# A change to a kernel

A Trainium2 kernel in raw Bass. Each change is traced through the code before it is run; then its result is given, and at the end why.

## The inputs

From the reference program:

~~~python
kernel_name = 'mk_seq_postln_d2_jaxref_r4_bc5e17'
~~~

The reference program's inputs, by name, type and shape:

~~~text
L0_attn_data: float32 [4, 512, 1024]
L0_attn_weight: float32 [1024, 1024]
L0_attn_mask: int32 [1024, 1024]
L0_ffn_gate_codes: int32 [2752, 1024]
L0_ffn_gate_scales: float32 [2752, 16]
L0_ffn_up_codes: int32 [2752, 1024]
L0_ffn_up_scales: float32 [2752, 16]
L0_ffn_down_codes: int32 [1024, 2752]
L0_ffn_down_scales: float32 [1024, 43]
L1_attn_wq: float32 [1024, 1024]
L1_attn_wk: float32 [1024, 1024]
L1_attn_wv: float32 [1024, 1024]
L1_attn_wo: float32 [1024, 1024]
L1_ffn_W: float32 [1024, 1024]
L1_ffn_b: float32 [1024]
L1_ffn_Wq: float32 [256, 1024]
L1_ffn_Wk: float32 [256, 1024]
L1_ffn_A: float32 [8, 16, 1024]
L1_ffn_Bm: float32 [8, 1024, 16]
~~~

## The kernel

This version passes the check below. Parts that the changes do not touch are left out, as marked.

~~~python
import numpy as np
import concourse.bass as bass
from concourse import mybir
from contextlib import ExitStack
F32 = mybir.dt.float32
F32R = mybir.dt.float32r
I32 = mybir.dt.int32
BF16 = mybir.dt.bfloat16
ALU = mybir.AluOpType
ACT = mybir.ActivationFunctionType
AX = mybir.AxisListType
P = 128
T, D = 2048, 1024
BATCH, SEQ = 4, 512
TILES = T // P
KT = D // P
BANK = 512
BLK = 32
I_FFN = 2752
CH = -(-I_FFN // P)
NF4_BLOCK = 64
HEADS, HD = 32, 32
GROUPS = 8
QK_GROUPS = 4
EXPERTS, DK, RANK = 8, 32, 16
EPS = 1e-5
SLOTS = 2
MASKED = -1e30
HI, LO = 0, 1
PASSES = ((LO, HI), (HI, LO), (HI, HI))
def one(ap):
    return ap.rearrange("a p n -> p (a n)")
class LayerNorm:
    STEPS = 15
    def __init__(self, nc, ctx, tag, sum_ready, seen, base=SLOTS, slots=2, in_place=False):
        sb = lambda name, shape, dt=F32: ctx.enter_context(nc.sbuf_tensor(f"{tag}_{name}", shape, dt))
        sem = lambda name: ctx.enter_context(nc.semaphore(f"{tag}_{name}"))
        self.nc = nc
        self.x = None if in_place else sb("x", [P, slots, D])
        self.stats = sb("stats", [P, slots, 2, 6])
        self.mv = sb("mv", [P, slots, 2])
        self.small = sb("small", [P, slots, 8])
        self.sum_ready, self.base = sum_ready, base
        self.steps = sem("steps")
        self.seen = seen
        self.x_ready = sem("x_ready")
# ... lines 47 to 71 left out
    def scalar(self, act, n, s, r, x_free=None, free_at=0):
        a, sm = self.nc.scalar, self.small[:, s, :]
        act.wait_ge(self.steps, (n + 1) * self.STEPS)
        if x_free is not None:
            act.wait_ge(x_free, free_at)
        a.activation(r if self.x is None else self.x[:, s, :], r, ACT.Identity, bias=sm[:, 4:5], scale=sm[:, 2:3]).then_inc(self.x_ready, 1)
class WeightSplit:
    def __init__(self, nc, ctx, tag, weight, w):
        sem = lambda name: ctx.enter_context(nc.semaphore(f"{tag}_{name}"))
        self.nc, self.weight, self.w = nc, weight, w
        self.raw = ctx.enter_context(nc.sbuf_tensor(f"{tag}_raw", [P, weight.shape[2]], F32))
        self.loaded, self.hi_ready, self.lo_ready = sem("loaded"), sem("hi_ready"), sem("lo_ready")
    def part(self, comp, k):
        return self.w[:, comp, bass.ds(k, 1), :].rearrange("p a n -> p (a n)")
    def sync(self, sp, k, first=False):
        if not first:
            sp.wait_ge(self.lo_ready, k)
        sp.dma_start(self.raw[:], one(self.weight[bass.ds(k, 1)])).then_inc(self.loaded, 16)
    def scalar(self, act, k):
        act.wait_ge(self.loaded, k * 16 + 16)
        self.nc.scalar.copy(self.part(HI, k), self.raw[:]).then_inc(self.hi_ready, 1)
    def vector(self, dve, k):
        dve.wait_ge(self.hi_ready, k + 1)
        self.nc.vector.tensor_tensor(self.part(LO, k), self.raw[:], self.part(HI, k).bitcast(F32),
                                     ALU.subtract).then_inc(self.lo_ready, 1)
def linear_ln(nc, tag, acts, resid, out, seen, weight=None, mask=None, w=None, side=None):
    with ExitStack() as ctx:
        sb = lambda name, shape, dt=F32: ctx.enter_context(nc.sbuf_tensor(f"{tag}_{name}", shape, dt))
        sem = lambda name: ctx.enter_context(nc.semaphore(f"{tag}_{name}"))
# ... lines 101 to 103 left out
        ps = ctx.enter_context(nc.psum_tensor(f"{tag}_ps", [P, 2, D], F32))
# ... lines 105 to 128 left out
        with nc.Block() as block:
# ... lines 130 to 177 left out
            def _(act):
                def split_hi(n, s, loads):
                    act.wait_ge(a_loaded[s], loads * 16)
                    act.wait_ge(y_ready, n + 1)
                    nc.scalar.copy(a[:, s, HI, :], a_raw[:, s, :]).then_inc(a_hi, 1)
                split_hi(0, 0, 1)
                split_hi(1, 1, 1)
                if mask is not None:
                    for k in range(KT):
                        act.wait_ge(w_masked, k + 1)
                        nc.scalar.copy(w[:, HI, k, :], w_raw[:, k % RAW, :]).then_inc(w_hi, 1)
                with act.Fori(0, TILES // 2 - 1) as j:
                    if side is not None:
                        side.scalar(act, j)
                    for s in range(2):
                        split_hi(j * 2 + 2 + s, s, j + 2)
                        ln.scalar(act, j * 2 + s, s, r[:, s, :], stored[s], j * 16 + 16)
                if side is not None:
                    side.scalar(act, KT - 1)
                for s in range(2):
                    ln.scalar(act, TILES - 2 + s, s, r[:, s, :], stored[s], TILES // 2 * 16)
            @block.vector
            def _(dve):
                v = nc.vector
                dve.sem_inc(sum_ready, SLOTS)
# ... lines 203 to 218 left out
                def weight_lo(k):
                    dve.wait_ge(w_hi, k + 1)
                    v.tensor_tensor(w[:, LO, k, :], w_raw[:, k % RAW, :], w[:, HI, k, :].bitcast(F32),
                                    ALU.subtract).then_inc(w_lo, 1)
                def split_lo(n, s):
                    dve.wait_ge(a_hi, n + 1)
                    v.tensor_tensor(a[:, s, LO, :], a_raw[:, s, :], a[:, s, HI, :].bitcast(F32),
                                    ALU.subtract).then_inc(a_lo, 1)
                def finish(n, s, loads):
                    dve.wait_ge(r_loaded[s], loads * 16)
                    dve.wait_ge(y_ready, n + SLOTS + 1)
                    v.tensor_tensor(r[:, s, :], ps[:, s, :], r[:, s, :], ALU.add).then_inc(sum_ready, 1)
# ... lines 231 to 254 left out
            def _(pe):
                pe.sem_inc(y_ready, SLOTS)
# ... lines 257 to 259 left out
                def products(s, h, kt):
                    for wa, wb in PASSES:
                        mm = nc.tensor.matmul(ps[:, s, h * BANK:(h + 1) * BANK], a[:, s, wa, kt * P:(kt + 1) * P],
# ... lines 263 to 266 left out
                def tile(n, s):
                    pe.wait_ge(a_lo, n + 1)
                    pe.wait_ge(sum_ready, n + 1)
                    for h in range(2):
                        for kt in range(KT):
                            mm = products(s, h, kt)
                    mm.then_inc(y_ready, 1)
                if mask is not None:
# ... lines 275 to 278 left out
                    for kt in range(KT):
# ... lines 280 to 282 left out
                        for s in range(2):
                            for h in range(2):
                                mm = products(s, h, kt)
                            if kt == KT - 1:
                                mm.then_inc(y_ready, 1)
# ... lines 288 to 290 left out
                with pe.Fori(1, TILES // 2) as j:
# ... lines 292 to 298 left out
def nf4_lines():
# ... lines 300 to 315 left out
    below.append(line(6, -1, [-NF4[6], np.float32(-1e-3)]))
    x = np.arange(16) - NF4_ZERO
    value = lambda lines: np.max([[np.float32(np.float64(np.float32(a)) * v + np.float64(np.float32(b))) for v in x]
# ... lines 319 to 370 stand in the diff
        above, below = sb("above", [P, D]), sb("below", [P, D])
        w = sb("w", [P, 2, 2, 2, D], F32R)
        act_g = sb("act_g", [P, 2, BANK])
        prod = sb("prod", [P, 2, BANK])
        ps = ctx.enter_context(nc.psum_tensor("up_ps", [P, 2, BATCH, BANK], F32))
# ... lines 376 to 379 left out
        folded = sem("folded")
        w_hi, w_lo = sem("w_hi"), sem("w_lo")
        down_stored = sem("down_stored")
# ... lines 383 to 388 stand in the diff
        LINES = hi_lines + lo_lines
        shifts = sb("shifts", [P, len(LINES)])
        shifts_set = sem("shifts_set")
        places = [above[:], line[:, 0, :], line[:, 1, :], line[:, 2, :],
                  below[:], line[:, 0, :], line[:, 1, :], line[:, 2, :]]
        def load_code(sp, c, m, slot):
            sp.dma_start(code[:, slot, :], one(codes[m][bass.ds(c, 1)])).then_inc(code_loaded[slot], 16)
        def load_scale(sp, c, m, slot):
            for h in range(2):
                dst = scale[64 * h:64 * h + 64, slot, :]
                if m == DOWN:
                    src = scales[m][bass.ds(c, 1), h, :].to_broadcast([64, D])
                    sp.dma_start(dst, src).then_inc(scale_loaded[slot], 16)
                else:
                    src = scales[m][bass.ds(c, 1), h].to_broadcast([64, KT, P])
                    sp.dma_start(dst.rearrange("p (k i) -> p k i", k=KT), src).then_inc(scale_loaded[slot], 16)
        def uses(k, slot):
            return (k - slot) // 2 + 1 if isinstance(k, int) else None
        with nc.Block() as block:
            @block.sync
            def _(sp):
                def after_unit(c, m, slot, k, c2, m2, load=True):
                    if load:
                        sp.wait_ge(line_ready, k * 8 + 8)
                        load_code(sp, c2, m2, slot)
                    if m == DOWN:
                        sp.wait_ge(folded, k * 8 + 8)
                        sp.dma_start(one(down_w[bass.ds(c, 1)]), scale[:, slot, :]).then_inc(down_stored, 16)
# ... lines 417 to 419 left out
                    if load:
                        load_scale(sp, c2, m2, slot)
                def store(c, tb):
                    sp.wait_ge(prod_ready, c * BATCH + tb + 1 + PS_FREE)
                    sp.dma_start(inter[bass.ds(c, 1), tb].rearrange("a p n -> p (a n)"),
                                 prod[:, tb % 2, :]).then_inc(prod_stored[tb % 2], 16)
                def nxt(c, m):
                    return (c + (m + 2) // 3, (m + 2) % 3)
# ... lines 428 to 435 stand in the diff
                            k = (c + 1) * 3 + tb
                            after_unit(c + 1, tb, (odd + 1 + tb) % 2, k, *nxt(c + 1, tb), load=tb < loads)
                        store(c, tb)
                with sp.Fori(0, CH // 2 - 1) as j:
# ... lines 440 to 446 left out
            def _(act):
                def unit(k, slot):
                    act.wait_ge(centered, k + 1)
                    for i, (a, b) in enumerate(LINES):
# ... lines 451 to 454 left out
                        x = code[:, slot, :].bitcast(F32)
                        func = ACT.Relu if i in (0, 4) else ACT.Identity
                        nc.scalar.activation(places[i], x, func, bias=shifts[:, i:i + 1], scale=a).then_inc(line_ready, 1)
                def silu(c, tb):
                    act.wait_ge(gate_ready, c * BATCH + tb + 1)
                    act.wait_ge(prod_ready, c * BATCH + tb - 1 + PS_FREE)
                    nc.scalar.activation(act_g[:, tb % 2, :], ps[:, GATE, tb, :], ACT.Silu).then_inc(silu_ready, 1)
                def chunk(c, odd, units):
                    for tb in range(BATCH):
                        if tb < 3 and units:
                            unit((c + 1) * 3 + tb, (odd + 1 + tb) % 2)
                        silu(c, tb)
# ... lines 467 to 472 stand in the diff
                chunk(CH - 2, 0, True)
                chunk(CH - 1, 1, False)
            @block.vector
            def _(dve):
# ... lines 477 to 479 left out
                dve.sem_inc(prod_ready, PS_FREE)
                for s in range(2):
                    dve.sem_inc(prod_stored[s], 16)
                def center(k, slot, loads):
                    dve.wait_ge(code_loaded[slot], loads * 16)
                    v.tensor_scalar(code[:, slot, :].bitcast(F32), code[:, slot, :], float(NF4_ZERO), None,
                                    ALU.subtract).then_inc(centered, 1)
                def fold(k, slot, loads):
# ... lines 488 to 495 left out
                    v.tensor_tensor(above[:], above[:], below[:], ALU.subtract).then_inc(folded, 1)
                    dve.wait_ge(folded, k * 8 + 7)
                    dve.wait_ge(scale_loaded[slot], loads * 32)
                    v.tensor_tensor(scale[:, slot, :], above[:], scale[:, slot, :], ALU.mult).then_inc(folded, 1)
                def split(c, m, slot, odd, k):
                    dve.wait_ge(folded, k * 8 + 8)
                    dve.wait_ge(up_ready, c * BATCH + W_FREE - BATCH)
                    v.tensor_copy(w[:, odd, m, HI, :], scale[:, slot, :]).then_inc(w_hi, 1)
                    dve.wait_ge(w_hi, c * 2 + m + 1)
                    v.tensor_tensor(w[:, odd, m, LO, :], scale[:, slot, :], w[:, odd, m, HI, :].bitcast(F32),
                                    ALU.subtract).then_inc(w_lo, 1)
                def unit(c, m, odd, slot, k, loads, next_loads, more=True):
                    fold(k, slot, loads)
                    if more:
                        center(k + 1, 1 - slot, next_loads)
                    if m != DOWN:
                        split(c, m, slot, odd, k)
                def product(c, tb, stores):
                    s = tb % 2
                    dve.wait_ge(silu_ready, c * BATCH + tb + 1)
                    dve.wait_ge(up_ready, c * BATCH + tb + 1 + W_FREE)
                    dve.wait_ge(prod_stored[s], stores * 16)
                    v.tensor_tensor(prod[:, s, :], act_g[:, s, :], ps[:, UP, tb, :], ALU.mult).then_inc(prod_ready, 1)
# ... lines 519 to 524 stand in the diff
                            rest = 3 * odd + 3 + tb
                            unit(c + 1, tb, 1 - odd, rest % 2, half * 6 + rest, half * 3 + rest // 2 + 1,
                                 half * 3 + (rest + 1) // 2 + 1,
                                 more=not (isinstance(c, int) and c == CH - 2 and tb == 2))
                        product(c, tb, half * 4 + 2 * odd + tb // 2 + 1)
                with dve.Fori(0, CH // 2 - 1) as j:
# ... lines 531 to 535 left out
            def _(pe):
                pe.sem_inc(up_ready, W_FREE)
                def chunk(c, odd):
                    pe.wait_ge(w_lo, c * 2 + 2)
                    for tb in range(BATCH):
                        pe.wait_ge(prod_ready, c * BATCH + tb + 1)
                        for m, ready in ((GATE, gate_ready), (UP, up_ready)):
                            for kt in range(KT):
                                for wa, wb in PASSES:
                                    mm = nc.tensor.matmul(ps[:, m, tb, :], w[:, odd, m, wa, kt * P:(kt + 1) * P],
                                                          xT[:, wb, kt, tb * BANK:(tb + 1) * BANK],
# ... lines 547 to 552 stand in the diff
def ffn_down(nc, inter, weight, resid, out, seen):
    with ExitStack() as ctx:
        sb = lambda name, shape, dt=F32: ctx.enter_context(nc.sbuf_tensor(f"down_{name}", shape, dt))
        sem = lambda name: ctx.enter_context(nc.semaphore(f"down_{name}"))
# ... lines 557 to 561 left out
        ps = ctx.enter_context(nc.psum_tensor("down_ps", [P, 4, D], F32))
# ... lines 563 to 574 left out
        def over_k(eng, step, first):
            for k in range(HEAD):
                step(k, k % 2, k // 2, first)
            with eng.Fori(HEAD // 2, CH // 2) as j:
                for s in range(2):
                    step(j * 2 + s, s, j, first)
        with nc.Block() as block:
            @block.sync
            def _(sp):
                def block_of(tb, first):
                    def step(k, s, pair, first):
                        if first:
                            if not (isinstance(k, int) and k < 2):
                                sp.wait_ge(w_lo, k - 1)
                            sp.dma_start(w_raw[:, s, :], one(weight[bass.ds(k, 1)])).then_inc(w_loaded[s], 16)
                        if not (first and isinstance(k, int) and k < 2):
                            sp.wait_ge(a_lo, tb * CH + k - 1)
                        sp.dma_start(a_raw[:, s, :], inter[bass.ds(k, 1), bass.ds(tb, 1)].rearrange("a b p n -> p (a b n)")
# ... lines 593 to 595 left out
                        if isinstance(k, int) and RESID_AT <= k < RESID_AT + 4:
# ... lines 597 to 599 left out
                            sp.dma_start(r[:, t, :], one(resid[bass.ds(tb * 4 + t, 1)])).then_inc(r_loaded[t], 16)
                    over_k(sp, step, first)
                def store(tb, t):
                    sp.wait_ge(ln.x_ready, tb * 4 + t + 1)
                    sp.dma_start(one(out[bass.ds(tb * 4 + t, 1)]), r[:, t, :]).then_inc(stored[t], 16)
# ... lines 605 to 612 left out
            def _(act):
                def block_of(tb, first):
                    def step(k, s, pair, first):
                        if first:
                            act.wait_ge(w_loaded[s], pair * 16 + 16)
                            nc.scalar.copy(w[:, HI, bass.ds(k, 1), :].rearrange("p a n -> p (a n)"), w_raw[:, s, :]).then_inc(w_hi, 1)
                        act.wait_ge(a_loaded[s], (tb * (CH // 2) + pair) * 16 + 16)
                        act.wait_ge(used, tb * CH + k + 1)
                        nc.scalar.copy(a[:, s, HI, :], a_raw[:, s, :]).then_inc(a_hi, 1)
                        if isinstance(k, int) and not first and NORM_AT <= k < NORM_AT + 4:
                            ln.scalar(act, tb * 4 - 4 + k - NORM_AT, k - NORM_AT, r[:, k - NORM_AT, :])
                    over_k(act, step, first)
                block_of(0, True)
                with act.Fori(1, BATCH) as tb:
                    block_of(tb, False)
                for t in range(4):
                    ln.scalar(act, (BATCH - 1) * 4 + t, t, r[:, t, :])
            @block.vector
            def _(dve):
                def add(n, t, loads):
                    dve.wait_ge(r_loaded[t], loads * 16)
                    dve.wait_ge(y_ready, n + 1)
                    nc.vector.tensor_tensor(r[:, t, :], ps[:, t, :], r[:, t, :], ALU.add).then_inc(sum_ready, 1)
                def block_of(tb, first):
                    def step(k, s, pair, first):
                        if first:
# ... lines 639 to 641 left out
                            nc.vector.tensor_tensor(lo, w_raw[:, s, :], hi, ALU.subtract).then_inc(w_lo, 1)
                        dve.wait_ge(a_hi, tb * CH + k + 1)
                        nc.vector.tensor_tensor(a[:, s, LO, :], a_raw[:, s, :], a[:, s, HI, :].bitcast(F32),
                                                ALU.subtract).then_inc(a_lo, 1)
# ... lines 646 to 652 left out
                dve.sem_inc(sum_ready, 4)
                block_of(0, True)
                with dve.Fori(1, BATCH) as tb:
# ... lines 656 to 661 left out
            def _(pe):
                pe.sem_inc(used, SLOTS)
                def products(tb, k, s, start, last, first):
# ... lines 665 to 667 left out
                    for t in range(4):
                        if start:
                            pe.wait_ge(sum_ready, tb * 4 + t + 1)
                        for h in range(2):
                            for wa, wb in PASSES:
                                rhs = w[:, wb, bass.ds(k, 1), h * BANK:(h + 1) * BANK].rearrange("p a n -> p (a n)")
                                mm = nc.tensor.matmul(ps[:, t, h * BANK:(h + 1) * BANK], a[:, s, wa, t * P:(t + 1) * P], rhs,
                                                      start=(start and (wa, wb) == PASSES[0]),
                                                      stop=(last and (wa, wb) == PASSES[-1]))
                        if last and t < 3:
                            mm.then_inc(y_ready, 1)
                    if last:
                        mm.then_inc(y_ready, 1)
                        pe.wait_ge(y_ready, tb * 4 + 4)
                        pe.sem_inc(used, 1)
                    else:
                        mm.then_inc(used, 1)
                def block_of(tb, first):
                    products(tb, 0, 0, True, False, first)
                    products(tb, 1, 1, False, False, first)
                    with pe.Fori(1, CH // 2 - 1) as j:
                        products(tb, j * 2, 0, False, False, first)
                        products(tb, j * 2 + 1, 1, False, False, first)
                    products(tb, CH - 2, 0, False, False, first)
                    products(tb, CH - 1, 1, False, True, first)
# ... lines 693 to 699 stand in the diff
        sem = lambda name: ctx.enter_context(nc.semaphore(f"qk_{name}"))
        w_raw = sb("w_raw", [P, KT * 2 * P])
        w = sb("w", [P, 2, 2, KT, 2, P], F32R)
        table = sb("table", [P, 2, 2, SEQ])
# ... lines 704 to 709 stand in the diff
        turned = sem("turned")
        out_hi, out_lo = sem("out_hi"), sem("out_lo")
        stored = [sem(f"stored{s}") for s in range(2)]
        W_FREE = 2 * BATCH
        PS_FREE = 2 * 6
        T_FREE = 2
        with nc.Block() as block:
# ... lines 717 to 722 stand in the diff
                        sp.wait_ge(w_lo, u + 1)
                        sp.dma_start(w_raw[:], one(weight[bass.ds(u + 1, 1)])).then_inc(w_loaded, 16)
                    for b in range(BATCH):
                        n, s = u * BATCH + b, b % 2
                        sp.wait_ge(out_lo, n * 2 + 2 + T_FREE)
                        for comp in range(2):
                            for ab in range(2):
                                sp.dma_start(out[bass.ds(u, 1), b, :, comp, ab].rearrange("a h j n -> (a h) j n"),
                                             o[:, s, comp, ab, :].bitcast(F32)).then_inc(stored[s], 16)
                with sp.Fori(0, UNITS - 1) as u:
                    unit(u)
                unit(UNITS - 1, last=True)
                for s in range(2):
                    sp.wait_ge(stored[s], (UNITS * BATCH // 2 + 1) * 64)
            @block.scalar
            def _(act):
                def split_hi(u, s):
                    act.wait_ge(w_loaded, u * 16 + 16)
                    act.wait_ge(y_ready, u * BATCH + BATCH)
                    nc.scalar.copy(w[:, s, HI].rearrange("p k a i -> p (k a i)"), w_raw[:]).then_inc(w_hi, 1)
                def outputs(u, b, stores):
                    n, s = u * BATCH + b, b % 2
                    for ab in range(2):
                        act.wait_ge(turned, n * 6 + 3 + 3 * ab + PS_FREE)
                        if ab == 0:
                            act.wait_ge(stored[s], stores * 64)
                        nc.scalar.copy(o[:, s, HI, ab, :], t[:, 2 * ab, :]).then_inc(out_hi, 1)
                def unit(u, s, more=True):
                    for b in range(BATCH):
                        outputs(u, b, u * 2 + b // 2 + 1)
# ... lines 753 to 758 stand in the diff
                unit(UNITS - 2, 0)
                unit(UNITS - 1, 1, more=False)
            @block.vector
            def _(dve):
                v = nc.vector
                def split_lo(u, s):
                    dve.wait_ge(w_hi, u + 1)
                    v.tensor_tensor(w[:, s, LO].rearrange("p k a i -> p (k a i)"), w_raw[:],
                                    w[:, s, HI].rearrange("p k a i -> p (k a i)").bitcast(F32),
                                    ALU.subtract).then_inc(w_lo, 1)
                def rotate(u, b, m):
                    n, s = u * BATCH + b, b % 2
                    dve.wait_ge(y_ready, n + 1 + W_FREE)
                    for ab in range(2):
                        dve.wait_ge(out_lo, n * 2 + ab - 1 + T_FREE)
                        v.tensor_tensor(t[:, 2 * ab, :], ps[:, s, 0, :], table[:, m, ab, :], ALU.mult).then_inc(turned, 1)
                        v.tensor_tensor(t[:, 2 * ab + 1, :], ps[:, s, 1, :], table[:, m, 1 - ab, :], ALU.mult).then_inc(turned, 1)
                        dve.wait_ge(turned, n * 6 + 3 * ab + 2 + PS_FREE)
                        v.tensor_tensor(t[:, 2 * ab, :], t[:, 2 * ab, :], t[:, 2 * ab + 1, :],
                                        ALU.add if ab else ALU.subtract).then_inc(turned, 1)
                    for ab in range(2):
                        dve.wait_ge(out_hi, n * 2 + ab + 1)
                        v.tensor_tensor(o[:, s, LO, ab, :], t[:, 2 * ab, :], o[:, s, HI, ab, :].bitcast(F32),
                                        ALU.subtract).then_inc(out_lo, 1)
                for s in range(2):
# ... lines 784 to 796 stand in the diff
                with dve.Fori(QK_GROUPS // 2, UNITS // 2 - 1) as j:
                    unit(j * 2, 0, 1)
                    unit(j * 2 + 1, 1, 1)
                unit(UNITS - 2, 0, 1)
                unit(UNITS - 1, 1, 1, more=False)
# ... lines 802 to 807 stand in the diff
                        pe.wait_ge(w_lo, u + 1)
                        for b in range(BATCH):
                            n, s = u * BATCH + b, b % 2
                            pe.wait_ge(turned, n * 6 + 6)
                            for ab in range(2):
                                for kt in range(KT):
                                    for wa, wb in PASSES:
                                        mm = nc.tensor.matmul(ps[:, s, ab, :], w[:, slot, wa, kt, ab, :],
                                                              xT[:, wb, kt, b * BANK:(b + 1) * BANK],
                                                              start=(kt == 0 and (wa, wb) == PASSES[0]),
                                                              stop=(kt == KT - 1 and (wa, wb) == PASSES[-1]))
                            mm.then_inc(y_ready, 1)
def project_v(nc, xT, weight, out):
    with ExitStack() as ctx:
        sb = lambda name, shape, dt=F32: ctx.enter_context(nc.sbuf_tensor(f"v_{name}", shape, dt))
        sem = lambda name: ctx.enter_context(nc.semaphore(f"v_{name}"))
# ... lines 824 to 826 left out
        ps = ctx.enter_context(nc.psum_tensor("v_ps", [P, TILES // 2, BANK], F32))
# ... lines 828 to 833 left out
        with nc.Block() as block:
            @block.sync
            def _(sp):
                for half in range(2):
                    for kt in range(0, KT, 2):
                        if half:
                            sp.wait_ge(w_lo, kt + 2)
                        sp.dma_start(w_raw[:, kt:kt + 2, :].rearrange("p k n -> p (k n)"),
                                     weight[half][:, kt * BANK:(kt + 2) * BANK]).then_inc(w_loaded[kt // 2], 16)
                with sp.Fori(0, 2) as half:
                    for n in range(TILES):
                        sp.wait_ge(taken, half * TILES + n + 1 + PS_FREE)
                        sp.dma_start(out[bass.ds(half * 2, 2), n // 4, n % 4].rearrange("u p c -> p u c"),
                                     o[:, n % 2, :].rearrange("p (u c) -> p u c", u=2)).then_inc(stored[n % 2], 16)
                for s in range(2):
                    sp.wait_ge(stored[s], (TILES + 1) * 16)
            @block.scalar
            def _(act):
                def split_hi(half, kt):
                    act.wait_ge(w_loaded[kt // 2], half * 16 + 16)
                    nc.scalar.copy(w[:, half, HI, kt, :], w_raw[:, kt, :]).then_inc(w_hi, 1)
                for half in range(2):
                    for kt in range(KT):
                        split_hi(half, kt)
                with act.Fori(0, 2) as half:
                    for n in range(TILES):
                        act.wait_ge(y_ready, half * TILES + n + 1)
                        act.wait_ge(stored[n % 2], (half * (TILES // 2) + n // 2 + 1) * 16)
                        nc.scalar.copy(o[:, n % 2, :], ps[:, n % (TILES // 2), :]).then_inc(taken, 1)
            @block.vector
            def _(dve):
                dve.sem_inc(taken, PS_FREE)
                for s in range(2):
                    dve.sem_inc(stored[s], 16)
                for half in range(2):
                    for kt in range(KT):
                        dve.wait_ge(w_hi, half * KT + kt + 1)
                        nc.vector.tensor_tensor(w[:, half, LO, kt, :], w_raw[:, kt, :], w[:, half, HI, kt, :].bitcast(F32),
                                                ALU.subtract).then_inc(w_lo, 1)
            @block.tensor
            def _(pe):
                with pe.Fori(0, 2) as half:
                    for group in range(2):
                        for kt in range(KT):
                            pe.wait_ge(w_lo, half * KT + kt + 1)
                            for t in range(TILES // 2):
                                n = group * (TILES // 2) + t
                                if kt == 0:
                                    pe.wait_ge(taken, half * TILES + n + 1)
                                for wa, wb in PASSES:
                                    rhs = w[:, bass.ds(half, 1), wb, kt, :].rearrange("p a n -> p (a n)")
                                    mm = nc.tensor.matmul(ps[:, t, :], xT[:, wa, kt, n * P:(n + 1) * P], rhs,
                                                          start=(kt == 0 and (wa, wb) == PASSES[0]),
                                                          stop=(kt == KT - 1 and (wa, wb) == PASSES[-1]))
                                if kt == KT - 1:
                                    mm.then_inc(y_ready, 1)
def attention(nc, ident, ident_b, above_b, qk, v, out, side, seen):
# ... lines 891 to 900 left out
    with ExitStack() as ctx:
        sb = lambda name, shape, dt=F32: ctx.enter_context(nc.sbuf_tensor(f"at_{name}", shape, dt))
        sem = lambda name: ctx.enter_context(nc.semaphore(f"at_{name}"))
        qk_sb = sb("qk", [P, 2, 2, 2, SEQ], F32R)
# ... lines 905 to 922 left out
        turned = sem("turned")
# ... lines 924 to 933 left out
        with nc.Block() as block:
            @block.sync
            def _(sp):
                def load_pair(n, p, s):
                    sp.wait_ge(s_ready, (n * 8 + 2 * p - 2) * 3 + S_BASE)
                    for m in range(2):
                        src = qk[m, bass.ds(n, 1), 2 * p:2 * p + 2].rearrange("a h c r t -> (a c) r h t")
                        for rows in range(4):
                            comp = rows % 2 if m == 0 else rows // 2
# ... lines 943 to 979 left out
            def _(pool):
                g = nc.gpsimd
                g.memset(vp[:], 0.0).then_inc(zeros_set, 1)
                pool.wait_ge(zeros_set, 1)
                def spread_v(n, gg):
                    if gg == 0:
                        pool.wait_ge(v_loaded, n * 16 + 16)
                    pool.wait_ge(head_done, n * 8 + gg * 4 - 4 + DONE_BASE)
                    pool.sem_inc(seen, 1)
                    g.tensor_copy(spread(gg), vc[:, :, gg * P:(gg + 1) * P].rearrange(
                        "p k (j d) -> p k j d", j=4)).then_inc(vp_ready, 1)
                with pool.Fori(0, NS) as n:
                    for gg in range(2):
                        spread_v(n, gg)
# ... lines 994 to 1079 left out
            def _(pe):
                def scores(n, hh):
                    i, slot = n * 8 + hh, (hh // 2) % 2
# ... lines 1083 to 1138 left out
        def _(pool):
            nc.gpsimd.memset(ident[:], 0.0).then_inc(filled, 1)
            nc.gpsimd.memset(above[:], 0.0).then_inc(filled, 1)
            pool.wait_ge(filled, 2)
            nc.gpsimd.affine_select(out=ident[:], in_=ident[:], compare_op=ALU.not_equal, fill=1.0, base=0,
                                    pattern=[[-1, P]], channel_multiplier=1).then_inc(shaped, 1)
            nc.gpsimd.affine_select(out=above[:], in_=above[:], compare_op=ALU.is_ge, fill=MASKED, base=0,
                                    pattern=[[-1, P]], channel_multiplier=1).then_inc(shaped, 1)
        @block.vector
        def _(dve):
            dve.wait_ge(shaped, 2)
            nc.vector.tensor_copy(ident_b[:], ident[:]).then_inc(ready, 1)
            nc.vector.tensor_copy(above_b[:], above[:]).then_inc(ready, 1)
        @block.tensor
        def _(pe):
            pe.wait_ge(ready, 2)
def ffn_lora(nc, x, w, bias, lora_b, ident, out, seen):
# ... lines 1156 to 1158 left out
    with ExitStack() as ctx:
        sb = lambda name, shape, dt=F32: ctx.enter_context(nc.sbuf_tensor(f"lora_{name}", shape, dt))
        sem = lambda name: ctx.enter_context(nc.semaphore(f"lora_{name}"))
# ... lines 1162 to 1164 left out
        xn = sb("xn", [P, 2, D])
        xT = sb("xT", [P, 2, 2, KT * P], F32R)
# ... lines 1167 to 1180 left out
        x_loaded = [sem(f"x_loaded{s}") for s in range(2)]
# ... lines 1182 to 1192 left out
        with nc.Block() as block:
# ... lines 1194 to 1216 left out
            def _(pool):
                for s in range(2):
                    pool.sem_inc(stored[s], 16)
                pool.wait_ge(bias_loaded, 16)
                with pool.Fori(0, TILES // 2) as j:
                    for s in range(2):
                        pool.wait_ge(x_loaded[s], j * 16 + 16)
                        pool.wait_ge(stored[s], j * 16 + 16)
                        pool.sem_inc(seen, 1)
                        nc.gpsimd.tensor_tensor(r[:, s, :], xn[:, s, :], bias_sb[:], ALU.add).then_inc(r_ready, 1)
            @block.scalar
            def _(act):
                a = nc.scalar
                act.sem_inc(ln.x_ready, X_BASE)
                def split_x(n, s):
                    act.wait_ge(x_turned, n + 1)
                    a.copy(xT[:, s, HI, :], ps_x[:]).then_inc(x_hi, 1)
                def tile(n, s, more=True):
# ... lines 1235 to 1240 left out
                    a.copy(hT[:, HI, :], ps_h).then_inc(h_hi, 1)
# ... lines 1242 to 1244 left out
                a.copy(b[:, HI, :], b_raw[:]).then_inc(b_hi, 1)
# ... lines 1246 to 1251 left out
            def _(dve):
                v = nc.vector
                dve.sem_inc(sum_ready, SLOTS)
                def split_x(n, s):
                    dve.wait_ge(x_hi, n + 1)
                    v.tensor_tensor(xT[:, s, LO, :], ps_x[:], xT[:, s, HI, :].bitcast(F32), ALU.subtract).then_inc(x_lo, 1)
                def tile(n, s, more=True):
# ... lines 1259 to 1279 left out
                    v.tensor_tensor(hT[:, LO, :], ps_h, hT[:, HI, :].bitcast(F32), ALU.subtract).then_inc(h_lo, 1)
# ... lines 1281 to 1286 left out
                v.tensor_tensor(b[:, LO, :], b_raw[:], b[:, HI, :].bitcast(F32), ALU.subtract).then_inc(b_lo, 1)
# ... lines 1288 to 1293 left out
            def _(pe):
                def transposes(s, loads):
                    pe.wait_ge(x_loaded[s], loads * 16)
# ... lines 1297 to 1299 left out
                def product(into, s, at, width, stop=True):
                    for kt in range(KT):
                        for wa, wb in PASSES:
                            m = nc.tensor.matmul(into, xT[:, s, wa, kt * P:(kt + 1) * P], w[:, wb, kt, at:at + width],
# ... lines 1304 to 1306 left out
                def tile(n, s, loads, more=True):
# ... lines 1308 to 1315 left out
                    nc.tensor.transpose(ps_h, h[:], ident[:]).then_inc(h_turned, 1)
# ... lines 1317 to 1326 left out
                with pe.Fori(0, TILES // 2 - 1) as j:
# ... lines 1328 to 1331 left out
def build(nc, x, x_turned, attn_w, attn_mask, codes, scales, qk_w, v_w, tables, o_w, lora_w, bias, lora_b, out):
    dram = lambda name, *shape: nc.dram_tensor(f"between_{name}", shape, F32, kind="Internal").ap()
    x1, x2, x3 = (dram(f"x{i}", TILES, P, D) for i in (1, 2, 3))
    down_w = dram("down_w", CH, P, D)
    inter = dram("inter", CH, BATCH, P, SEQ)
    qk = dram("qk", 2 * QK_GROUPS, BATCH, 8, 2, 2, HD // 2, SEQ)
    v = dram("v", QK_GROUPS, BATCH, SEQ // P, P, 2 * P)
    heads = dram("heads", QK_GROUPS, TILES, P, 2 * P)
    with ExitStack() as ctx:
        sb = lambda name, dt: ctx.enter_context(nc.sbuf_tensor(name, [P, P], dt))
        ident, above = sb("ident", F32), sb("above", F32)
        ident_b, above_b = sb("ident_b", BF16), sb("above_b", BF16)
# ... lines 1344 to 1356 stand in the diff
            with ExitStack() as beside:
                attention(nc, ident, ident_b, above_b,
                          qk.rearrange("(m u) b h c a j t -> m (u b) h c (a j) t", m=2),
# ... lines 1360 to 1362 left out
            lora_wt = late.enter_context(nc.sbuf_tensor("lora_wt", [P, 2, KT, lora_w.shape[2]], F32R))
            with ExitStack() as beside:
                linear_ln(nc, "l1", heads.rearrange("u n p i -> n p u i"), x2, x3, seen, w=o_wt,
                          side=WeightSplit(nc, beside, "lora_wt", lora_w, lora_wt))
            ffn_lora(nc, x3, lora_wt, bias, lora_b, ident, out, seen)
def kernel(L0_attn_data, L0_attn_weight, L0_attn_mask, L0_ffn_gate_codes, L0_ffn_gate_scales, L0_ffn_up_codes,
# ... lines 1369 to 1379 left out
    put("attn_w", np.asarray(L0_attn_weight).T.reshape(KT, P, D))
    put("attn_mask", np.asarray(L0_attn_mask).T.reshape(KT, P, D))
# ... lines 1382 to 1389 left out
    put("down_codes", np.pad(np.asarray(L0_ffn_down_codes).T, ((0, pad), (0, 0)),
# ... lines 1391 to 1393 left out
    put("down_scales", np.pad(np.asarray(L0_ffn_down_scales).T,
# ... lines 1395 to 1420 left out
~~~

## The check

Each version is built for the chip and then run in the instruction-level simulator with its race detector on. The run must end, and the outputs must be finite and agree with the reference within bounds. A version can fail by a data race, a semaphore race, a deadlock, NaN or inf, wrong values, a read of memory that it has not written, or a refusal by the build. The simulator fills memory that was never written with NaN and refuses most reads of bytes that still belong to an earlier tile.

## Change 1, to the kernel above

~~~diff
--- before.py
+++ after.py
@@ -319,52 +319,57 @@
                                   for a, b in lines] + [np.zeros(16)], axis=0)
     assert np.array_equal(np.float32(value(above)) - np.float32(value(below)), NF4)
     return above, below
-def transpose_tokens(nc, tag, x, xT, ident):
-    with ExitStack() as ctx:
-        sb = lambda name, shape, dt=F32: ctx.enter_context(nc.sbuf_tensor(f"{tag}_{name}", shape, dt))
+class TokenTranspose:
+    PAIRS = TILES // 2
+    def __init__(self, nc, ctx, tag, x, xT, ident, xn, ps):
         sem = lambda name: ctx.enter_context(nc.semaphore(f"{tag}_{name}"))
-        xn = sb("xn", [P, 2, D])
-        ps = ctx.enter_context(nc.psum_tensor(f"{tag}_ps", [P, 2, D], F32))
-        x_loaded = [sem(f"x_loaded{s}") for s in range(2)]
-        turned, hi_ready, lo_ready = sem("turned"), sem("hi_ready"), sem("lo_ready")
-        part = lambda comp, n: xT[:, comp, :, bass.ds(n * P, P)]
-        with nc.Block() as block:
-            @block.sync
-            def _(sp):
-                for s in range(2):
-                    sp.dma_start(xn[:, s, :], x[s]).then_inc(x_loaded[s], 16)
-                with sp.Fori(1, TILES // 2) as j:
-                    for s in range(2):
-                        sp.wait_ge(turned, j * 2 + s - 1)
-                        sp.dma_start(xn[:, s, :], one(x[bass.ds(j * 2 + s, 1)])).then_inc(x_loaded[s], 16)
-            @block.tensor
-            def _(pe):
-                with pe.Fori(0, TILES // 2) as j:
-                    for s in range(2):
-                        pe.wait_ge(x_loaded[s], j * 16 + 16)
-                        pe.wait_ge(lo_ready, j * 2 + s + 1)
-                        for kt in range(KT):
-                            mm = nc.tensor.transpose(ps[:, s, kt * P:(kt + 1) * P], xn[:, s, kt * P:(kt + 1) * P], ident[:])
-                        mm.then_inc(turned, 1)
-            @block.scalar
-            def _(act):
-                with act.Fori(0, TILES // 2) as j:
-                    for s in range(2):
-                        act.wait_ge(turned, j * 2 + s + 1)
-                        nc.scalar.copy(part(HI, j * 2 + s), ps[:, s, :].rearrange("p (k t) -> p k t", k=KT)).then_inc(hi_ready, 1)
-            @block.vector
-            def _(dve):
-                dve.sem_inc(lo_ready, SLOTS)
-                with dve.Fori(0, TILES // 2) as j:
-                    for s in range(2):
-                        dve.wait_ge(hi_ready, j * 2 + s + 1)
-                        nc.vector.tensor_tensor(part(LO, j * 2 + s), ps[:, s, :].rearrange("p (k t) -> p k t", k=KT),
-                                                part(HI, j * 2 + s).bitcast(F32), ALU.subtract).then_inc(lo_ready, 1)
+        self.nc, self.x, self.xT, self.ident, self.xn, self.ps = nc, x, xT, ident, xn, ps
+        self.loaded = [sem(f"x_loaded{s}") for s in range(2)]
+        self.turned, self.hi_ready, self.lo_ready = sem("turned"), sem("hi_ready"), sem("lo_ready")
+    def psum(self, s):
+        return self.ps[s].rearrange("p m (k t) -> p m k t", t=P)
+    def part(self, comp, n):
+        return self.xT[:, comp, :, bass.ds(n * P, P)].rearrange("p (m k) t -> p m k t", m=2)
+    def sync(self, sp, start, end):
+        def load(j, slot):
+            for s in range(2):
+                sp.dma_start(self.xn[2 * slot + s], one(self.x[bass.ds(j * 2 + s, 1)])).then_inc(self.loaded[slot], 16)
+        if start == 0:
+            load(0, 0)
+            load(1, 1)
+        with sp.Fori(max(start // 2, 1), end // 2) as i:
+            for slot in range(2):
+                sp.wait_ge(self.turned, i * 4 + 2 * slot - 2)
+                load(i * 2 + slot, slot)
+    def tensor(self, pe, start, end):
+        with pe.Fori(start // 2, end // 2) as i:
+            for slot in range(2):
+                pe.wait_ge(self.loaded[slot], i * 32 + 32)
+                for s in range(2):
+                    pe.wait_ge(self.lo_ready, i * 4 + 2 * slot + s + 1)
+                    for kt in range(KT):
+                        mm = self.nc.tensor.transpose(self.ps[s][:, kt // 4, kt % 4 * P:(kt % 4 + 1) * P],
+                                                      self.xn[2 * slot + s][:, kt * P:(kt + 1) * P], self.ident[:])
+                    mm.then_inc(self.turned, 1)
+    def scalar(self, act, start, end):
+        with act.Fori(start, end) as j:
+            for s in range(2):
+                act.wait_ge(self.turned, j * 2 + s + 1)
+                self.nc.scalar.copy(self.part(HI, j * 2 + s), self.psum(s)).then_inc(self.hi_ready, 1)
+    def vector(self, dve, start, end):
+        if start == 0:
+            dve.sem_inc(self.lo_ready, SLOTS)
+        with dve.Fori(start, end) as j:
+            for s in range(2):
+                dve.wait_ge(self.hi_ready, j * 2 + s + 1)
+                self.nc.vector.tensor_tensor(self.part(LO, j * 2 + s), self.psum(s),
+                                             self.part(HI, j * 2 + s).bitcast(F32), ALU.subtract).then_inc(self.lo_ready, 1)
 GATE, UP, DOWN = range(3)
-def ffn_up(nc, xT, codes, scales, down_w, inter):
+def ffn_up(nc, x, ident, codes, scales, down_w, inter):
     with ExitStack() as ctx:
         sb = lambda name, shape, dt=F32: ctx.enter_context(nc.sbuf_tensor(f"up_{name}", shape, dt))
         sem = lambda name: ctx.enter_context(nc.semaphore(f"up_{name}"))
+        xT = sb("xT", [P, 2, KT, T], F32R)
         code = sb("code", [P, 2, D], I32)
         scale = sb("scale", [P, 2, D])
         line = sb("line", [P, 3, D])
@@ -383,6 +388,9 @@
         gate_ready, up_ready = sem("gate_ready"), sem("up_ready")
         silu_ready, prod_ready = sem("silu_ready"), sem("prod_ready")
         prod_stored = [sem(f"prod_stored{s}") for s in range(2)]
+        turn = TokenTranspose(nc, ctx, "t1", x, xT, ident,
+                              [w[:, 1, m, comp, :].bitcast(F32) for m in range(2) for comp in range(2)],
+                              [ps[:, m, 2:4, :] for m in range(2)])
         W_FREE = 2 * BATCH
         PS_FREE = BATCH
         hi_lines, lo_lines = nf4_lines()
@@ -428,8 +436,11 @@
                 for m in (GATE, UP):
                     load_code(sp, 0, m, m % 2)
                     load_scale(sp, 0, m, m % 2)
+                turn.sync(sp, 0, 4)
                 for m in range(3):
                     after_unit(0, m, m % 2, m, *nxt(0, m))
+                    if m == 0:
+                        turn.sync(sp, 4, turn.PAIRS)
                 def chunk(c, odd, units, loads=3):
                     for tb in range(BATCH):
                         if tb < 3 and units:
@@ -467,6 +478,8 @@
                 act.wait_ge(shifts_set, len(LINES))
                 for k in range(3):
                     unit(k, k % 2)
+                    if k < 2:
+                        turn.scalar(act, k * 4, k * 4 + 4)
                 with act.Fori(0, CH // 2 - 1) as j:
                     chunk(j * 2, 0, True)
                     chunk(j * 2 + 1, 1, True)
@@ -519,6 +532,8 @@
                 center(0, 0, 1)
                 for k in range(3):
                     unit(0, k, 0, k % 2, k, k // 2 + 1, (k + 1) // 2 + 1)
+                    if k < 2:
+                        turn.vector(dve, k * 4, k * 4 + 4)
                 def chunk(c, odd, units, half):
                     for tb in range(BATCH):
                         if tb < 3 and units:
@@ -547,6 +562,8 @@
                                                           start=(kt == 0 and (wa, wb) == PASSES[0]),
                                                           stop=(kt == KT - 1 and (wa, wb) == PASSES[-1]))
                             mm.then_inc(ready, 1)
+                turn.tensor(pe, 0, turn.PAIRS)
+                pe.wait_ge(turn.lo_ready, TILES + SLOTS)
                 with pe.Fori(0, CH // 2) as j:
                     chunk(j * 2, 0)
                     chunk(j * 2 + 1, 1)
@@ -693,7 +710,7 @@
                 block_of(0, True)
                 with pe.Fori(1, BATCH) as tb:
                     block_of(tb, False)
-def project_qk(nc, xT, weight, tables, out):
+def project_qk(nc, x, ident, xT, weight, tables, out):
     UNITS = 2 * QK_GROUPS
     with ExitStack() as ctx:
         sb = lambda name, shape, dt=F32: ctx.enter_context(nc.sbuf_tensor(f"qk_{name}", shape, dt))
@@ -704,6 +721,10 @@
         t = sb("t", [P, 4, SEQ])
         o = sb("o", [P, 2, 2, 2, SEQ], F32R)
         ps = ctx.enter_context(nc.psum_tensor("qk_ps", [P, 2, 2, BANK], F32))
+        turn = TokenTranspose(nc, ctx, "t2", x, xT, ident,
+                              [w[:, 1, comp].bitcast(F32).rearrange("p k a i -> p (k a i)")[:, h * D:(h + 1) * D]
+                               for comp in range(2) for h in range(2)],
+                              [ps[:, s] for s in range(2)])
         table_loaded = sem("table_loaded")
         w_loaded, w_hi, w_lo = sem("w_loaded"), sem("w_hi"), sem("w_lo")
         y_ready = sem("y_ready")
@@ -717,6 +738,7 @@
             @block.sync
             def _(sp):
                 sp.dma_start(w_raw[:], weight[0]).then_inc(w_loaded, 16)
+                turn.sync(sp, 0, turn.PAIRS)
                 sp.dma_start(table[:], tables.rearrange("m i p n -> p m i n")).then_inc(table_loaded, 16)
                 def unit(u, last=False):
                     if not last:
@@ -753,6 +775,7 @@
                         if b == 0 and more:
                             split_hi(u + 1, 1 - s)
                 split_hi(0, 0)
+                turn.scalar(act, 0, turn.PAIRS)
                 with act.Fori(0, UNITS // 2 - 1) as j:
                     unit(j * 2, 0)
                     unit(j * 2 + 1, 1)
@@ -784,13 +807,14 @@
                     dve.sem_inc(stored[s], 64)
                 dve.sem_inc(turned, PS_FREE)
                 dve.sem_inc(out_lo, T_FREE)
-                dve.wait_ge(table_loaded, 16)
                 def unit(u, s, m, more=True):
                     for b in range(BATCH):
                         rotate(u, b, m)
                         if b == 0 and more:
                             split_lo(u + 1, 1 - s)
                 split_lo(0, 0)
+                turn.vector(dve, 0, turn.PAIRS)
+                dve.wait_ge(table_loaded, 16)
                 with dve.Fori(0, QK_GROUPS // 2) as j:
                     unit(j * 2, 0, 0)
                     unit(j * 2 + 1, 1, 0)
@@ -802,6 +826,8 @@
             @block.tensor
             def _(pe):
                 pe.sem_inc(y_ready, W_FREE)
+                turn.tensor(pe, 0, turn.PAIRS)
+                pe.wait_ge(turn.lo_ready, TILES + SLOTS)
                 with pe.Fori(0, UNITS // 2) as j:
                     for slot in range(2):
                         u = j * 2 + slot
@@ -1344,13 +1370,10 @@
         seen = ctx.enter_context(nc.semaphore("seen"))
         make_constants(nc, ident, above, ident_b, above_b)
         linear_ln(nc, "l0", x_turned, x, x1, seen, weight=attn_w, mask=attn_mask)
-        with nc.sbuf_tensor("xT1", [P, 2, KT, T], F32R) as xT:
-            transpose_tokens(nc, "t1", x1, xT, ident)
-            ffn_up(nc, xT, codes, scales, down_w, inter)
+        ffn_up(nc, x1, ident, codes, scales, down_w, inter)
         ffn_down(nc, inter, down_w, x1, x2, seen)
-        with nc.sbuf_tensor("xT2", [P, 2, KT, T], F32R) as xT:
-            transpose_tokens(nc, "t2", x2, xT, ident)
-            project_qk(nc, xT, qk_w, tables, qk)
+        with nc.sbuf_tensor("xT", [P, 2, KT, T], F32R) as xT:
+            project_qk(nc, x2, ident, xT, qk_w, tables, qk)
             project_v(nc, xT, v_w, v)
         with ExitStack() as late:
             o_wt = late.enter_context(nc.sbuf_tensor("o_wt", [P, 2, KT, D], F32R))
~~~

### Trace

1. Hunks, in diff order.
- `transpose_tokens` becomes class `TokenTranspose`: semaphores `x_loaded0/1`, `turned`, `hi_ready`, `lo_ready`; four borrowed `xn` buffers and two borrowed PSUM slots.
- `ffn_up` takes `x, ident` and allocates `up_xT`, 2·8·2048·4 = 131072 B per partition.
- `turn` in `ffn_up`: `xn` = `w[:, 1, m, comp, :]`, PSUM = `ps[:, m, 2:4, :]`, which is banks 2,3 and 6,7.
- SP of `ffn_up`: `turn.sync(sp, 0, 4)`, then `turn.sync(sp, 4, 8)` after `after_unit(0, 0)`.
- ACT and DVE: pairs 0..3 after unit 0, pairs 4..7 after unit 1.
- PE: `turn.tensor`, then a wait for `lo_ready` 18.
- `project_qk`: the same, with `xn` = halves of `w[:, 1, comp]` and PSUM = `ps[:, s]`. The table load on SP and the table wait on DVE move after the transposes.
- `build`: the separate transpose calls go.

2. Shapes. `ps[s]` is [P, 2, 512]. For kt = 5 the transpose writes `[:, 1, 128:256]`, which stays within one bank. `psum(s)` is [P, 2, 4, 128]. `part` is [P, 8, 128] split to [P, 2, 4, 128], so block kt = 4m + k matches. There are three free dims per operand, and the binary opcode takes 3-D patterns. In qk, `w[:, 1, comp]` flattens to 2048 elements, and its two halves of 1024 give four [P, 1024] buffers. The list order comp, h gives indices 0..3, matching `2 * slot + s`.

3. Operand rules. Transpose inputs are F32 views (`bitcast(F32)`) with an F32 `ident`, and the output is F32 PSUM. ACT reads PSUM and writes SBUF. DVE has one PSUM input and one SBUF input. DMA touches only SBUF and DRAM. Does the builder object to F32R storage also being written as F32 by DMA? The matmul data itself still comes from `tensor_copy` and `tensor_tensor` into the F32R view of `w`. The Trainium skill does not say more, so this stays a small build risk.

4. Load slots, hand run. `sync(0, 4)`: `load(0, 0)` and `load(1, 1)`, then `Fori(1, 2)`. At i=1, slot 0 waits for turned 2 (tiles 0,1 consumed) and loads pair 2; slot 1 waits for turned 4 and loads pair 3. `sync(4, 8)`: i=2 waits for 6 and 8 and loads pairs 4,5; i=3 waits for 10 and 12 and loads pairs 6,7. Pair 6 replaces pair 4 (tiles 8,9), which are finished at turned = 10.

5. Two DMAs share `loaded[slot]`; can a partial sum pass the wait? PE waits `i * 32 + 32`, the full total of both. The next pair on that slot is issued only after `turned` shows that PE has passed that wait. Waits of 32, 64, 96 and 128 each have one possible set of increments.

6. PSUM reuse. Tile n needs `lo_ready` ≥ n + 1. Tile 0 passes on the initial 2. Tile 2 needs 3, so tile 0's DVE subtract is complete. Tile 15 needs 16, so tile 13 is done. That subtract waited for `hi_ready`, so ACT's read of the bank is over too. The other slot lies in other banks, so PE writing slot 1 while ACT or DVE reads slot 0 is no bank collision.

7. Is ffn_up's first matmul safe on banks 2,3,6,7 and on xT? `pe.wait_ge(turn.lo_ready, TILES + SLOTS)` is 18 = 2 + 16. The last subtract is therefore complete, and with it every HI copy.

8. Can `w[:, 1]` be overwritten while it serves as `xn`? The split of c=1 waits up_ready ≥ 4 + 8 − 4 = 8, which the initial `pe.sem_inc(up_ready, W_FREE)` already meets, so that wait protects nothing. DVE's queue does, however. The c=1 split sits in `chunk(0)`, after `turn.vector(4, 8)`, whose last wait is `hi_ready` 16. That needs ACT's wait on turned 16, so every transpose has completed. The three units with c=0 write only `w[:, 0]`. The chain of waits closes it.

9. Deadlock in ffn_up, first part. SP reaches `turned` ≥ 2 with codes and scales 0 and 1 already issued. PE needs `lo_ready` 1, which DVE posts only after unit 0. Unit 0 on DVE needs code 0, scale 0, ACT's lines, and `center(1, ...)` with code 1: all issued. Its split needs up_ready 4, and 8 is there. `lo_ready` then becomes 2. ACT has finished unit 0 and goes through tiles 0..7, all loaded by `sync(0, 4)`.

10. Second part. `after_unit(0, 0)` waits for line_ready 8 and loads code (0, DOWN) into slot 0. Lines 417-419 are left out, but DVE has finished unit 0's split by its own order before the transposes. On `sync(4, 8)`, turned 10 needs tile 9, hence lo_ready 10 = 2 + 8, met by the first half. Turned 12 needs tile 11 and lo_ready 12, so DVE must have passed unit 1. Its `center(2, 0, 2)` waits `code_loaded[0]` ≥ 32, and that load was issued before `sync(4, 8)`. Unit 1's scales were loaded at the start. ACT's unit 1 needs centered 2, posted in DVE's unit 0. The halves therefore proceed, and afterwards `after_unit(0, 1)` supplies code 3 for `center(3, 1, 2)`. No cycle.

11. project_qk order. SP loads `w_raw`, then x tiles, then tables. ACT runs `split_hi(0, 0)` with y_ready ≥ 4, met by the initial 8, into slot 0 only. DVE's `split_lo(0, 0)` follows, then `sem_inc(lo_ready, 2)`. Would DVE stall on the table before transposing? `dve.wait_ge(table_loaded, 16)` now comes after `turn.vector`, matching SP's late load; the first table read, in `rotate`, is below it.

12. qk `w[:, 1]`: `split_hi(1, 1)` waits y_ready 8, again met at the start. It follows `turn.scalar(0, 8)` on ACT, which waited for turned 16. DVE's `split_lo(1, 1)` follows that through `w_hi` 2. PE's matmuls into `ps` come after lo_ready 18. The names `qk_turned` and `t2_turned` are distinct semaphores.

13. Removed block boundary: it had placed all of xT before any reader. PE is the only reader in both functions and has the 18 wait; `project_v` starts after qk's block. Space: `up_xT` replaces `xT1` beside the same buffers: 131072 + 8192 + 8192 + 12288 + 8192 + 32768 + 4096 + 4096 + 32 = 208928 B. The constants add 1536, making 210464, under about 208 KiB, the same as before. `Fori(1, 2)` has one trip, as does the existing `Fori(QK_GROUPS // 2, UNITS // 2 - 1)`.

14. Weighing: no fault was found. The riskiest access is the loading of x into `w[:, 1]`, whose free-wait is already met at the start; `dve.wait_ge(self.hi_ready, j * 2 + s + 1)` at 16, behind ACT's wait on turned 16, closes it. The forecast is a pass, with the F32 view over F32R storage and the left-out lines as residual risk.

Verdict before the run: it passes the check (chance of passing: 88 in 100).

### Result

The version passed the check.

## Why change 1 passed

A near version deadlocked:

~~~text
DeadlockException: Deadlock detected!
simulate(): machine quiescent with 22 timeline(s) still parked — deadlock:
  Core 0: SP waits for PE, PE waits for DVE, DVE waits for SP.
  The program has branches, so an instruction said to be still to come may never run.
  Core 0: SP is stuck at I-10228 (FusedRegOps, just before kernel.py:336): t1_turned (S
~~~

From that version to this one:

~~~diff
--- before.py
+++ after.py
@@ -331,11 +331,12 @@
     def part(self, comp, n):
         return self.xT[:, comp, :, bass.ds(n * P, P)].rearrange("p (m k) t -> p m k t", m=2)
-    def sync(self, sp):
+    def sync(self, sp, start, end):
         def load(j, slot):
             for s in range(2):
                 sp.dma_start(self.xn[2 * slot + s], one(self.x[bass.ds(j * 2 + s, 1)])).then_inc(self.loaded[slot], 16)
-        load(0, 0)
-        load(1, 1)
-        with sp.Fori(1, self.PAIRS // 2) as i:
+        if start == 0:
+            load(0, 0)
+            load(1, 1)
+        with sp.Fori(max(start // 2, 1), end // 2) as i:
             for slot in range(2):
                 sp.wait_ge(self.turned, i * 4 + 2 * slot - 2)
@@ -390,5 +391,5 @@
         turn = TokenTranspose(nc, ctx, "t1", x, xT, ident,
                               [w[:, 1, m, comp, :].bitcast(F32) for m in range(2) for comp in range(2)],
-                              [ps[:, :, tb, :] for tb in (2, 3)])
+                              [ps[:, m, 2:4, :] for m in range(2)])
         W_FREE = 2 * BATCH
         PS_FREE = BATCH
@@ -436,7 +437,9 @@
                     load_code(sp, 0, m, m % 2)
                     load_scale(sp, 0, m, m % 2)
-                turn.sync(sp)
+                turn.sync(sp, 0, 4)
                 for m in range(3):
                     after_unit(0, m, m % 2, m, *nxt(0, m))
+                    if m == 0:
+                        turn.sync(sp, 4, turn.PAIRS)
                 def chunk(c, odd, units, loads=3):
                     for tb in range(BATCH):
@@ -736,5 +739,5 @@
             def _(sp):
                 sp.dma_start(w_raw[:], weight[0]).then_inc(w_loaded, 16)
-                turn.sync(sp)
+                turn.sync(sp, 0, turn.PAIRS)
                 sp.dma_start(table[:], tables.rearrange("m i p n -> p m i n")).then_inc(table_loaded, 16)
                 def unit(u, last=False):
~~~

The likeliest break is the point on SP where the x loads meet the code loads. SP runs its queue in order, and so does DVE.

DVE does unit 0, tiles 0 to 7, unit 1, tiles 8 to 15. Inside unit 1, `center(k + 1, 1 - slot, next_loads)` is `center(2, 0, 2)`, which waits for `code_loaded[0]` at 32. The second 16 comes only from `after_unit(0, 0)` on SP.

The near version issued all of `turn.sync(sp)` before any `after_unit`. SP's last trip waits `i * 4 + 2 * slot - 2`: 10, then 12. Tiles 8 and 9 need `lo_ready` 9 and 10, and 2 + 8 gives 10, so `turned` reaches 10. Tile 10 needs `lo_ready` 11, which needs DVE past unit 1. The result is the cycle the message prints: SP waits for PE, PE for DVE, DVE for SP, with SP at `t1_turned`. The value 12 is recounted from the code; the message is cut before it.

Here `turn.sync(sp, 0, 4)` asks only for `turned` 2 and 4. `after_unit(0, 0)` then issues the code of unit 2, and `turn.sync(sp, 4, turn.PAIRS)` follows. The rule comes from the code: an in-order queue must issue what unblocks a consumer before waiting on that consumer's later work. The changed PSUM views use the same four banks and play no part.

On a chip. No chip run of this version is shown, and a pass in the simulator leaves that open.

The trace in hindsight. The forecast was right. Step 10 decided it: it traced `turned` 12 back to DVE's unit 1 and `code_loaded[0]` 32, issued "before `sync(4, 8)`", which is exactly what the near version lacked.

Step 13 says "PE is the only reader in both functions". DVE also reads `self.part(HI, j * 2 + s).bitcast(F32)`, ordered by its `hi_ready` wait. Step 3's "comes from `tensor_copy` and `tensor_tensor`" fits `ffn_up` only; `project_qk` fills HI with `nc.scalar.copy`. Neither changes the verdict.

The pass settles step 3's build doubt about F32 views over F32R storage. Steps 9 and 10 rested partly on left-out lines, in `after_unit` and `fold`; the run shows no deadlock there.

To carry over. When a load stream is merged into an in-order DMA queue beside another stream, take each wait's highest value, follow it to the engine that must advance, and check that every load this engine needs on the way is issued before that wait.
